# A change to a kernel

A Trainium2 kernel in raw Bass. Each change is traced through the code before it is run; then its result is given, and at the end why.

## The kernel

This version passes the check below. Parts that the changes do not touch are left out, as marked.

~~~python
import numpy as np
import concourse.bass as bass
from concourse import mybir
from contextlib import ExitStack
P = 128
F32 = mybir.dt.float32
ALU = mybir.AluOpType
ACT = mybir.ActivationFunctionType
# ... lines 9 to 14 stand in the diff
    if isinstance(value, int) and value <= 0:
        return
    eng.wait_ge(sem, value)
def slots(eng, n, lag, body):
    for s in range(lag):
        body(s)
    with eng.Fori(lag, n) as s:
        body(s)
    for s in range(n, n + lag):
        body(s)
# ... lines 25 to 27 left out
def inside(i, n):
    return not isinstance(i, int) or 0 <= i < n
def build(nc, x, W_in, W_z, conv_w, conv_b, dt_bias, A_log, D_param, norm_pre_w, norm_gated_w, W_out,
          w_router, w1, b1, w2, b2, c_in, wmod, consts, out):
    NB, T, D = x.shape
    NC = T // P
    NT = NB * NC
    NX = norm_gated_w.shape[0] // P
    DI = NX * P
    NH = A_log.shape[0]
    HD = DI // NH
    NBLK = NX + 2
    KC = conv_w.shape[1]
    NE, _, HID = w1.shape
    NK = HID // P
# ... lines 43 to 58 stand in the diff
            return ctx.enter_context(nc.sbuf_tensor(name, shape, dt))
        def pb(name, shape, dt=F32):
            return ctx.enter_context(nc.psum_tensor(name, shape, dt))
# ... lines 62 to 71 stand in the diff
        cst = sb("cst", [P, C["all"].stop])
        ident, triS, triI = cst[:, 0:P], cst[:, P:2 * P], cst[:, 2 * P:3 * P]
        ropeC, ropeS = cst[:, 3 * P:3 * P + T], cst[:, 3 * P + T:3 * P + 2 * T]
        ones = sb("ones", [P, P])
        eps = sb("eps", [P, 1])
        rows = sb("rows", [64, P])
# ... lines 78 to 88 left out
        wr_sb = sb("wr_sb", [P, NE])
        b2B = sb("b2B", [P, NE, P])
# ... lines 91 to 110 left out
        big = sb("big", [P, 8, T])
# ... lines 112 to 119 left out
        cth = [sb("cth_a", [P, T])[:, :], sb("cth_b", [P, T])[:, :]]
        rhsL = [big[:, 4, :], big[:, 5, :]]
        E4 = [big[:, 6, :], big[:, 7, :]]
        M4 = [sb("M4a", [P, NH * P]), sb("M4b", [P, NH * P])]
        xB = sb("xB", [P, NC, DI + P])
# ... lines 125 to 142 left out
        ms = sb("ms", [P, 2, 1])
# ... lines 144 to 177 stand in the diff
        xtT = yz[:, 0, :].rearrange("p (i d) -> p i d", i=2)
# ... lines 179 to 185 stand in the diff
        s_gd, s_gm, s_ge = sem("gate_diag"), sem("gate_mm"), sem("gate_evac")
# ... lines 187 to 200 left out
        b_sd, b_S, b_Y, b_yo, b_yd, b_ys, b_yz, b_ss = (sem("b_sdec"), sem("b_state"), sem("b_Y"), sem("b_yo"), sem("b_yd"),
# ... lines 202 to 225 stand in the diff
        CONV0, CONV1, CONV_T, CONV2 = -7, -6, -5, -4
# ... lines 227 to 249 left out
        def tiles(eng, stage):
            for u in range(-RING, RING):
                stage(u, u % RING)
            with eng.Fori(1, TILES // RING - 1) as j:
                for u in range(RING):
                    stage(RING * j + u, u)
            for t in range(TILES - RING, TILES + RING):
                stage(t, t % RING)
        def tile(t, u, lag):
# ... lines 259 to 265 stand in the diff
            return ap.unsqueeze(2).broadcast_to([P, NH, n])
# ... lines 267 to 271 left out
        def _(sp):
# ... lines 273 to 284 left out
            def fetch(b, par):
                wait(sp, b_z, NC * (b - 1))
                wait(sp, b_O, NC * (b - 1))
                for i, src in enumerate((hT, qT)):
                    sp.dma_start(hq[:, par, i, :], tokens(src, b)).then_inc(s_hq[par], 16)
# ... lines 290 to 294 left out
            sp.wait_ge(s_md, 16)
# ... lines 296 to 312 stand in the diff
                for k in range(TOPK):
                    sp.dma_start(res[:, b, k, :, :], res_d[k * NTOK + b * T:k * NTOK + (b + 1) * T, :].rearrange(
                        "(c p) d -> p c d", p=P)).then_inc(f_ld[b], 16)
            with sp.Fori(0, NB) as b:
                sp.wait_ge(f_x, b + 1)
                sp.dma_start(out[bass.ds(b, 1), :, :].rearrange("b (c p) d -> p (b c) d", p=P),
                             x_sb[:, bass.ds(b, 1), :, :].rearrange("p b c d -> p (b c) d")).then_inc(d_st, 16)
            sp.wait_ge(d_st, 16 * NB)
        @block.scalar
        def _(act):
# ... lines 323 to 335 left out
            nc.scalar.activation(negA[:, :], hb[:, NH:2 * NH], ACT.Exp).then_inc(s_pra, 1)
            for b in range(NB):
                act.wait_ge(s_gm, b + 1)
                for k in range(NX):
                    nc.scalar.activation(woB[:, b, k, :], bank[g_bank[b % 2]][:, k * P:(k + 1) * P],
                                         ACT.Copy, scale=cols[:, R_NG + k:R_NG + k + 1])
# ... lines 342 to 350 stand in the diff
            act.wait_ge(s_rl2, 1)
            nc.scalar.activation(rstd[:, :], lnv[:, :], ACT.Exp, scale=-0.5).then_inc(s_rs, 1)
# ... lines 353 to 380 left out
            def slot(b, par, c):
# ... lines 382 to 415 left out
                if i := at(b, par, c, -1):
                    k, _, _, cc = i
                    wait(act, b_L, k - 1)
                    for h in range(NH):
                        ins = nc.scalar.activation(rhsL[cc % 2][:, h * P:(h + 1) * P], triI, ACT.Copy,
                                                   scale=dtA[:, bass.ds(k, 1), h])
# ... lines 422 to 436 left out
            act.wait_ge(s_stc, 2)
# ... lines 438 to 459 stand in the diff
                    n, v = i
                    act.wait_ge(e_T, n + 1)
                    wait(act, e_h, n - 1)
                    nc.scalar.activation(xtT[:, v % 2, :], bank[2 + v % 2][:, 0:P], ACT.Copy).then_inc(e_Te, 1)
                if i := tile(t, u, 0):
                    t, u = i
                    act.wait_ge(e_h, t + 1)
                    wait(act, e_o, t - 1)
                    for k in range(NK):
                        ins = nc.scalar.activation(gT[:, u % 2, k * P:(k + 1) * P], bank[u % 2][:, k * P:(k + 1) * P],
# ... lines 470 to 480 stand in the diff
            nc.gpsimd.memset(eps[:, :], EPS).then_inc(s_one, 1)
# ... lines 482 to 491 left out
            def slot(b, par, c):
# ... lines 493 to 522 left out
                if i := at(b, par, c, LAG_T):
# ... lines 524 to 530 left out
                    nc.gpsimd.tensor_tensor(rg[:, q, :], ms[:, q, :], nhalf[:, :], ALU.pow).then_inc(b_rg, 1)
                if i := at(b, par, c, LAG_Y):
                    k, _, _, cc = i
                    pool.wait_ge(b_yd, k + 1)
# ... lines 535 to 561 stand in the diff
# ... lines 562 to 602 left out
# ... lines 603 to 610 stand in the diff
            ins.then_inc(s_gd, 1)
            def stats(b):
                for c in range(NC):
                    ins = nc.vector.bn_stats(st6[:, bass.ds(NC * b + c, 1), :].rearrange("p a m -> p (a m)"),
                                             x_sb[:, bass.ds(b, 1), c, :].rearrange("p b d -> p (b d)"))
                ins.then_inc(s_st, 1)
# ... lines 617 to 634 left out
            def normalise(b, xh):
                for c in range(NC):
                    ins = nc.vector.tensor_scalar(xh[:, c * P:(c + 1) * P],
                                                  x_sb[:, bass.ds(b, 1), c, :].rearrange("p b d -> p (b d)"),
                                                  mv[:, 0, bass.ds(NC * b + c, 1)],
                                                  rstd[:, bass.ds(NC * b + c, 1)], ALU.subtract, ALU.mult)
                return ins
# ... lines 642 to 667 left out
            def link(ins):
                chain[0] += 1
                ins.then_inc(s_link, 1)
                dve.wait_ge(s_link, chain[0])
# ... lines 672 to 757 left out
# ... lines 758 to 872 stand in the diff
                    n, v = i
                    e = dve.value_load(t_exp[0:1, bass.ds(n, 1)], min_val=0, max_val=NE - 1)
                    wait(dve, e_h, n - 1)
                    nc.vector.tensor_copy(w1c[:, v % 2, :], w1_sb[:, bass.ds(e, 1), :].rearrange("p e h -> p (e h)"))
# ... lines 877 to 900 stand in the diff
                nc.vector.tensor_tensor(x_sb[:, b, :, :], x_sb[:, b, :, :], r1, ALU.add).then_inc(f_x, 1)
        @block.tensor
        def _(pe):
            pe.wait_ge(s_cst, 16 * 6)
            nc.tensor.transpose(bank[0][:, 0:NR], rows[0:NR, :], ident[0:NR, 0:NR]).then_inc(s_pre, 1)
# ... lines 906 to 913 left out
            for j in range(6):
                mm = nc.tensor.matmul(bank[1][:, 64 + j * NB:64 + (j + 1) * NB], wmod_sb[:, j * P:(j + 1) * P], siluc[:, 1, :],
# ... lines 916 to 963 left out
            def slot(b, par, c):
# ... lines 965 to 1023 left out
                if i := at(b, par, c, LAG_O):
# ... lines 1025 to 1029 left out
                    for i in range(NX):
                        nc.tensor.matmul(bank[6][:, 2 * P:3 * P], ynT[:, cc % 2, i * P:(i + 1) * P],
                                         woB[:, bass.ds(kb, 1), i, :].rearrange("p b d -> p (b d)"),
                                         start=(i == 0), stop=(i == NX - 1))
# ... lines 1034 to 1066 stand in the diff
                    n, v = i
                    pe.wait_ge(e_ld[v], 16 * (nth(n, v, RING) + 1))
                    wait(pe, e_Te, n - 1)
                    nc.tensor.transpose(bank[2 + v % 2][:, 0:P], xt[:, v, 0:P], ident).then_inc(e_T, 1)
                if i := tile(t, u, 0):
# ... lines 1072 to 1075 left out
                    for k in range(NK):
                        mm = nc.tensor.matmul(bank[v % 2][:, k * P:(k + 1) * P], w1c[:, v % 2, k * P:(k + 1) * P], xtT[:, v % 2, :],
                                              start=True, stop=True)
                    mm.then_inc(e_h, 1)
                if i := tile(t, u, 1):
# ... lines 1081 to 1083 left out
                    for k in range(NK):
                        mm = nc.tensor.matmul(bank[4 + v % 2][:, 0:P], gT[:, v % 2, k * P:(k + 1) * P],
                                              w2c[:, v % 4, k * P:(k + 1) * P], start=(k == 0), stop=(k == NK - 1))
                    mm.then_inc(e_o, 1)
# ... lines 1088 to 1090 left out
NAMES = {"x": "L0_attn_x", "W_in": "L0_attn_W_in", "W_z": "L0_attn_W_zxbcdt", "conv_w": "L0_attn_conv_w",
         "conv_b": "L0_attn_conv_b", "dt_bias": "L0_attn_dt_bias", "A_log": "L0_attn_A_log", "D_param": "L0_attn_D_param",
# ... lines 1093 to 1128 stand in the diff
    from concourse.bass_utils import run_bass_kernel_spmd
# ... lines 1130 to 1137 left out
~~~

## The check

Each version is built for the chip and then run in the instruction-level simulator with its race detector on. The run must end, and the outputs must be finite and agree with the reference within bounds. A version can fail by a data race, a semaphore race, a deadlock, NaN or inf, wrong values, a read of memory that it has not written, or a refusal by the build. The simulator fills memory that was never written with NaN and refuses most reads of bytes that still belong to an earlier tile.

## Change 1, to the kernel above

~~~diff
--- before.py
+++ after.py
@@ -9,6 +9,7 @@
 AX = mybir.AxisListType.X
 EPS = 1e-5
 BIG = 1.0e30
+WHOLE = 12582912.0
 TOPK = 2
 I32, U32 = mybir.dt.int32, mybir.dt.uint32
 def wait(eng, sem, value):
@@ -43,16 +44,11 @@
     ZB, XB0, DT0 = 0, DI, DI + NBLK * P
     assert D == P and T == 512
     NTOK = NB * T
-    REG = NTOK + P
     RING = 8
-    TILES = -(-(TOPK * NTOK // P + NE - 1) // RING) * RING
-    NDUM = RING
-    RW = P + 2
-    RID, RWT = P, P + 1
-    assert TILES - TOPK * NTOK // P <= NDUM
-    C = layout(NB, NC, NE, TILES, NDUM)
-    rows_d = nc.dram_tensor("dispatched_rows", [NE * REG + NDUM * P, RW], F32, kind="Internal").ap()
-    res_d = nc.dram_tensor("expert_results", [TOPK * NTOK + (NE + NDUM) * P, P], F32, kind="Internal").ap()
+    TILES = -(-(TOPK * NT + NE - 1) // RING) * RING
+    C = layout(NB, NC, NE, TILES)
+    h2_d = nc.dram_tensor("second_layernorm_rows", [NTOK, P], F32, kind="Internal").ap()
+    res_d = nc.dram_tensor("expert_results", [TOPK * NTOK + TILES * P, P], F32, kind="Internal").ap()
     mod_d = nc.dram_tensor("modulation_rows", [2, NB, P], F32, kind="Internal").ap()
     with ExitStack() as ctx:
         def sb(name, shape, dt=F32):
@@ -62,10 +58,9 @@
         def sem(name):
             return ctx.enter_context(nc.semaphore(name))
         x_sb = sb("x_sb", [P, NB, NC, P])
-        hold = sb("hold", [P, NB * TOPK * NC * RW])
+        hold = sb("hold", [P, 2 * NB * T])
         qT = hold[:, 0:NB * T].rearrange("p (b t) -> p b t", b=NB)
         hT = hold[:, NB * T:2 * NB * T].rearrange("p (b t) -> p b t", b=NB)
-        xrow = hold[:, :].rearrange("p (b k c r) -> p b k c r", k=TOPK, c=NC, r=RW)
         res = hold[:, 0:2 * NB * T].rearrange("p (b k c d) -> p b k c d", k=TOPK, c=NC, d=P)
         w1_sb = sb("w1_sb", [P, NE, HID])
         w2_sb = sb("w2_sb", [P, NE, NK, P])
@@ -144,34 +139,38 @@
         rg = sb("rg", [P, 2, 1])
         nhalf = sb("nhalf", [P, 1])
         xo = sb("xo", [P, P])
-        xh2, xm, h2T = (big[:, 2 * i:2 * i + 2, :].rearrange("p b t -> p (b t)") for i in range(3))
-        NG = 2 * NC
+        xh2 = [big[:, 2 * i:2 * i + 2, :].rearrange("p b t -> p (b t)") for i in range(2)]
+        xm = [big[:, 4 + 2 * i:6 + 2 * i, :].rearrange("p b t -> p (b t)") for i in range(2)]
+        h2T = M4
         shB, scB = (xbcT[:, 0, 2 * i:2 * i + 2, :].rearrange("p k (a d) -> p (k a) d", d=P) for i in range(2))
-        lg = sb("lg", [P, NG, NE])
-        eq = sb("eq", [P, NG, NE])
-        rest = sb("rest", [P, NG, NE])
-        oh = sb("oh", [P, TOPK, NG, NE])
-        top = sb("top", [P, TOPK, NG])
-        pick = sb("pick", [P, TOPK, NG])
-        ex = sb("ex", [P, NG, NE + 1])
-        zsum = sb("zsum", [P, 2, NG])
-        chosen = sb("chosen", [P, NG, NE])
-        before = sb("before", [P, NG + 1, NE])
-        place = sb("place", [P, NG, NE])
-        where = sb("where", [P, TOPK, NG, NE])
-        posf = sb("posf", [P, TOPK, NG])
-        pos = sb("pos", [P, NB // 2, TOPK * NG], U32)
-        tick = sb("tick", [P, 1])
+        NP = 2 * NC
+        NA = NT * NE
+        def routed(i, n=1):
+            return hold[:, i * NA:(i + n) * NA].rearrange("p (a e) -> p a e", e=NE)
+        lg, eq, rest, chosen, place = (routed(i) for i in range(5))
+        oh, where = (hold[:, i * NA:(i + 2) * NA].rearrange("p (k a e) -> p k a e", k=TOPK, e=NE) for i in (5, 7))
+        scan = [routed(9), routed(10), hold[:, 11 * NA:12 * NA + NE].rearrange("p (a e) -> p a e", e=NE)]
+        ex = hold[:, 13 * NA:14 * NA + NT].rearrange("p (a e) -> p a e", e=NE + 1)
+        cells = hold[:, 15 * NA:15 * NA + TILES * NE]
+        isplace = hold[:, 18 * NA:18 * NA + 16 * P].rearrange("p (i d) -> p i d", d=P)
+        istile = hold[:, 26 * NA:26 * NA + 16 * TILES].rearrange("p (i n) -> p i n", n=TILES)
+        top = sb("top", [P, TOPK, NT])
+        pick = sb("pick", [P, NT])
+        zsum = sb("zsum", [P, NT])
+        wts = sb("wts", [P, TOPK, NT])
+        posf = sb("posf", [P, TOPK * NT])
+        plo = sb("plo", [P, TOPK * NT])
+        phi = sb("phi", [P, TOPK * NT])
         desc = sb("desc", [P, NE])
-        count = sb("count", [P, NE])
-        cmp_ = xB[0:1, 0:2, :].rearrange("p c d -> p (c d)")
-        tiles_e = sb("tiles_e", [1, NE])
-        ends_e = sb("ends_e", [1, NE])
-        tl = cth[0][0:1, 0:4 * TILES].rearrange("p (i n) -> p i n", i=4)
-        t_base = sb("t_base", [1, TILES], I32)
+        tiles_e = sb("tiles_e", [P, NE])
+        ends_e = sb("ends_e", [P, NE])
+        first_e = sb("first_e", [P, NE])
+        E_ = cth[0][:, 0:TILES]
+        tb, tsel = (cth[1][:, i * TILES:(i + 1) * TILES] for i in range(2))
         t_exp = sb("t_exp", [1, TILES], I32)
-        padpos = sb("padpos", [P, NE], U32)
-        xt = sb("xt", [P, RING, RW])
+        src_ix = sb("src_ix", [P, TILES], U32)
+        dst_ix = sb("dst_ix", [P, TILES], U32)
+        xt = sb("xt", [P, RING, P])
         w1c = big[:, 0:2, :]
         w2c = big[:, 2:6, :]
         gT = big[:, 6:8, :]
@@ -179,7 +178,6 @@
         b1c = sb("b1c", [P, 4, NK])
         b2c = M4[0][:, :].rearrange("p (i d) -> p i d", i=4)
         yt = M4[1][:, :].rearrange("p (i d) -> p i d", i=4)
-        idt = [sb(f"idt{i}", [P, 1], U32) for i in range(4)]
         bank = [pb(f"bank{i}", [P, 512]) for i in range(8)]
         s_cst, s_wts, s_x, s_moe = sem("constants_loaded"), sem("weights_loaded"), [sem(f"x_loaded_{b}") for b in range(NB)], sem("moe_weights_loaded")
         s_one, s_pre, s_prd, s_pra = sem("memsets_done"), sem("prep_pe"), sem("prep_dve"), sem("prep_act")
@@ -202,24 +200,20 @@
                                                         sem("b_ysum"), sem("b_yz"), sem("b_ss"))
         b_ms, b_rg, b_yT, b_yTe, b_O, b_xo, b_x2 = (sem("b_ms"), sem("b_rg"), sem("b_yT"), sem("b_yT_evac"), sem("b_out"),
                                                     sem("b_xo"), sem("b_x2"))
-        c_xh, c_T, c_ev, c_lg, c_le = (sem("c_normalised"), sem("c_transposed"), sem("c_columns"), sem("c_logits"),
-                                       sem("c_logits_read"))
         s_link = sem("softplus_link")
         s_mr2 = sem("mod_rows_product")
         s_mr, s_md, s_mb = sem("mod_rows"), sem("mod_rows_stored"), sem("mod_rows_spread")
-        s_dd, s_pd = sem("padding_ids"), sem("padding_tiles_stored")
-        c_row, c_link, c_exi, c_exp, c_cho, c_rk, c_pos = (sem("c_rows"), sem("c_link"), sem("c_exp_in"), sem("c_exp"),
-            sem("c_chosen"), sem("c_ranks"), sem("c_positions"))
-        c_xm, c_bef = sem("c_values"), sem("c_before")
-        c_sc = sem("c_scattered")
-        t_cnt, t_pad, t_tab, t_link, t_psc = (sem("t_counts"), sem("t_pad_ready"), sem("t_table"), sem("t_link"),
-                                              sem("t_padding_scattered"))
+        c_xh, c_sx, c_xm, c_T, c_ev, c_lg, c_h2 = (sem("c_normalised"), sem("c_scaled"), sem("c_shifted"), sem("c_transposed"),
+                                                   sem("c_columns"), sem("c_logits"), [sem(f"c_rows_stored_{g}") for g in range(NB // 2)])
+        c_link, c_exi, c_exp, c_cho, c_scan, c_rk, c_cnt = (sem("c_link"), sem("c_exp_in"), sem("c_exp"), sem("c_chosen"),
+                                                           sem("c_scanned"), sem("c_ranks"), sem("c_counts"))
+        t_pos, t_pl, t_tl, t_mm, t_src, t_tab = (sem("t_positions"), sem("t_isplace"), sem("t_istile"), sem("t_table_product"),
+                                                 sem("t_indices"), sem("t_experts"))
         e_ld = [sem(f"e_loaded_{i}") for i in range(RING)]
-        e_T, e_Te, e_w, e_h, e_g, e_o, e_y, e_id = (sem("e_transposed"), sem("e_columns"), sem("e_weights"), sem("e_hidden"),
-                                                    sem("e_gelu"), sem("e_out"), sem("e_weighted"), sem("e_ids"))
-        e_tk = sem("e_tick")
+        e_T, e_Te, e_w, e_h, e_g, e_o, e_y, e_b = (sem("e_transposed"), sem("e_columns"), sem("e_weights"), sem("e_hidden"),
+                                                    sem("e_gelu"), sem("e_out"), sem("e_result"), sem("e_bias"))
         e_sc = [sem(f"e_scattered_{i}") for i in range(4)]
-        f_ld, f_x, f_link, d_st = [sem(f"f_loaded_{b}") for b in range(NB)], sem("f_x"), sem("f_link"), sem("stored")
+        f_w, f_ld, f_x, f_link, d_st = sem("f_weighted"), [sem(f"f_loaded_{b}") for b in range(NB)], sem("f_x"), sem("f_link"), sem("stored")
         g_bank = (5, 7)
         block = ctx.enter_context(nc.Block())
         LAG_Y, LAG_T, LAG_O = 2, 3, 4
@@ -259,7 +253,6 @@
             return (t - lag, (u - lag) % RING) if inside(t - lag, TILES) else None
         def nth(t, u, ring):
             return t // ring if isinstance(t, int) else (t - u) * (RING // ring) // RING + u // ring
-        LINKS = 18 + NG - 1
         def by_head(ap):
             return ap.rearrange("p (h q) -> p h q", h=NH)
         def per_head(ap, n):
@@ -296,17 +289,10 @@
             sp.wait_ge(b_Y, NC * (NB - 1))
             for i, dst in enumerate((shB, scB)):
                 sp.dma_start(dst, mod_d[i:i + 1, :, :].broadcast_to([P, NB, P])).then_inc(s_mb, 16)
-            sp.wait_ge(t_tab, 1)
-            sp.wait_ge(c_sc, 16 * TOPK * NC * NB)
-            sp.wait_ge(t_psc, 16 * NE)
-            sp.wait_ge(s_pd, 16)
-            def load(t, u):
-                if i := tile(t, u, 0):
-                    t, u = i
-                    base = sp.value_load(t_base[0:1, bass.ds(t, 1)], min_val=0, max_val=NE * REG + (NDUM - 1) * P)
-                    wait(sp, e_y, t - RING + 1)
-                    sp.dma_start(xt[:, u, :], rows_d[bass.ds(base, P), :]).then_inc(e_ld[u], 16)
-            tiles(sp, load)
+            for g in range(NB // 2):
+                sp.wait_ge(c_xm, 2 * g + 2)
+                sp.dma_start(h2_d[g * NP * P:(g + 1) * NP * P, :].rearrange("(n p) d -> p n d", p=P),
+                             xm[g % 2].rearrange("p (n d) -> p n d", d=P)).then_inc(c_h2[g], 16)
             for i in range(4):
                 sp.wait_ge(e_sc[i], 16 * TILES // 4)
             for b in range(NB):
@@ -342,9 +328,6 @@
                 nc.scalar.activation(gbB[:, b, :], bank[g_bank[b % 2]][:, NX * P:(NX + 1) * P], ACT.Copy).then_inc(s_ge, 1)
             act.wait_ge(s_mr, 1)
             act.dma_start(mod_d.rearrange("i b d -> b i d"), modrow[:, :, :]).then_inc(s_md, 16)
-            act.wait_ge(s_dd, 1)
-            act.dma_start(rows_d[NE * REG:NE * REG + NDUM * P, :].rearrange("(n p) r -> p n r", p=P), xt[:, :, :]
-                          ).then_inc(s_pd, 16)
             act.wait_ge(s_one, 1)
             act.wait_ge(s_stc, 1)
             nc.scalar.activation(lnv[:, :], mv[:, 1, :], ACT.Ln, bias=eps[:, 0:1]).then_inc(s_rl2, 1)
@@ -438,22 +421,13 @@
             nc.scalar.activation(lnv[:, :], mv[:, 1, :], ACT.Ln, bias=eps[:, 0:1]).then_inc(s_rl2, 1)
             act.wait_ge(s_rl2, 2)
             nc.scalar.activation(rstd[:, :], lnv[:, :], ACT.Exp, scale=-0.5).then_inc(s_rs, 1)
-            def phase_c(s):
-                if inside(s, NB // 2):
-                    wait(act, c_lg, s)
-                    for i in range(2):
-                        act.wait_ge(c_T, 2 * s + i + 1)
-                        nc.scalar.activation(h2T[:, i * T:(i + 1) * T], bank[i][:, :], ACT.Copy).then_inc(c_ev, 1)
-                    act.wait_ge(c_xm, 2 * s + 2)
-                    for i in range(2):
-                        ins = nc.scalar.activation(xrow[:, bass.ds(2 * s + i, 1), :, :, 0:P].rearrange("p b k c d -> p (b k) c d"),
-                                                   xm[:, i * T:(i + 1) * T].rearrange("p (a c d) -> p a c d", a=1, c=NC
-                                                                                      ).broadcast_to([P, TOPK, NC, P]), ACT.Copy)
-                    ins.then_inc(c_row, 1)
-                if inside(s - 1, NB // 2):
-                    act.wait_ge(c_exi, s)
-                    nc.scalar.activation(ex[:, :, :], ex[:, :, :], ACT.Exp).then_inc(c_exp, 1)
-            slots(act, NB // 2, 1, phase_c)
+            for g in range(NB // 2):
+                for i in range(2):
+                    act.wait_ge(c_T, 2 * g + i + 1)
+                    wait(act, c_lg, g)
+                    nc.scalar.activation(h2T[i][:, :], bank[i][:, :], ACT.Copy).then_inc(c_ev, 1)
+            act.wait_ge(c_exi, 2)
+            nc.scalar.activation(ex, ex, ACT.Exp).then_inc(c_exp, 1)
             act.preload_act_table(ACT.Gelu_apprx_tanh)
             def gelus(t, u):
                 if i := tile(t, u, -1):
@@ -470,11 +444,15 @@
                                                    ACT.Gelu_apprx_tanh, bias=b1c[:, u % 4, k:k + 1])
                     ins.then_inc(e_g, 1)
             tiles(act, gelus)
+            for b in range(NB):
+                act.wait_ge(f_ld[b], 16 * TOPK)
+                for c in range(NC):
+                    ins = nc.scalar.activation(res[:, b, 0, c, :], res[:, b, 0, c, :], ACT.Copy,
+                                               scale=wts[:, 0, NC * b + c:NC * b + c + 1])
+                ins.then_inc(f_w, 1)
         @block.gpsimd
         def _(pool):
             nc.gpsimd.memset(ones[:, :], 1.0)
-            nc.gpsimd.memset(before[:, :, :], 0.0)
-            nc.gpsimd.memset(xt[:, :, :], 0.0)
             nc.gpsimd.memset(nhalf[:, :], -0.5)
             for e in range(NE):
                 nc.gpsimd.memset(desc[:, e:e + 1], float(NE - e))
@@ -535,27 +513,34 @@
                     wait(pool, b_yz, k)
                     nc.gpsimd.tensor_tensor(ys[:, :], yo[:, :], yd[:, :], ALU.add).then_inc(b_ys, 1)
             phase_b(pool, slot)
+            pool.wait_ge(s_mb, 32)
             for g in range(NB // 2):
-                pool.wait_ge(c_pos, g + 1)
-                pool.wait_ge(c_row, g + 1)
-                for n in range(TOPK * NG):
-                    k, b, c = n // NG, 2 * g + n % NG // NC, n % NC
-                    nc.gpsimd.indirect_dma_start(rows_d, bass.IndirectOffsetOnAxis(pos[:, g, n:n + 1], 0),
-                                                 xrow[:, b, k, c, :], None).then_inc(c_sc, 16)
-            pool.wait_ge(t_pad, 1)
-            for e in range(NE):
-                nc.gpsimd.indirect_dma_start(rows_d, bass.IndirectOffsetOnAxis(padpos[:, e:e + 1], 0), xt[:, e, :], None
-                                             ).then_inc(t_psc, 16)
-            def store(t, u):
-                if i := tile(t, u, 1):
-                    n, v = i
-                    pool.wait_ge(e_id, n + 1)
+                for i in range(2):
+                    pool.wait_ge(c_xh, 2 * g + i + 1)
+                    x3 = xh2[g % 2][:, i * T:(i + 1) * T].rearrange("p (c d) -> p c d", d=P)
+                    nc.gpsimd.tensor_tensor(x3, x3, scB[:, 2 * g + i:2 * g + i + 1, :].broadcast_to([P, NC, P]), ALU.mult
+                                            ).then_inc(c_sx, 1)
+            pool.wait_ge(t_pos, 1)
+            for i in range(TOPK * NT):
+                wait(pool, t_mm, i // 8 - 1)
+                ins = nc.gpsimd.tensor_scalar(istile[:, i % 16, :], cst[:, C["tile"]], phi[:, i:i + 1],
+                                              cst[:, C["ids"]][:, i:i + 1], ALU.is_equal, ALU.mult)
+                if i % 8 == 7:
+                    ins.then_inc(t_tl, 1)
+            for g in range(NB // 2):
+                pool.wait_ge(c_h2[g], 16)
+            pool.wait_ge(t_src, 1)
+            AHEAD = 4
+            for t in range(TILES + AHEAD):
+                if t < TILES:
+                    wait(pool, e_T, t - RING + 1)
+                    nc.gpsimd.indirect_dma_start(xt[:, t % RING, :], None, h2_d,
+                                                 bass.IndirectOffsetOnAxis(src_ix[:, t:t + 1], 0)).then_inc(e_ld[t % RING], 16)
+                if t >= AHEAD:
+                    n = t - AHEAD
                     pool.wait_ge(e_y, n + 1)
-                    wait(pool, e_tk, n)
-                    nc.gpsimd.tensor_tensor(tick[:, :], nhalf[:, :], nhalf[:, :], ALU.add).then_inc(e_tk, 1)
-                    nc.gpsimd.indirect_dma_start(res_d, bass.IndirectOffsetOnAxis(idt[v % 4][:, 0:1], 0), yt[:, v % 4, :], None
-                                                 ).then_inc(e_sc[v % 4], 16)
-            tiles(pool, store)
+                    nc.gpsimd.indirect_dma_start(res_d, bass.IndirectOffsetOnAxis(dst_ix[:, n:n + 1], 0), yt[:, n % 4, :], None
+                                                 ).then_inc(e_sc[n % 4], 16)
         @block.vector
         def _(dve):
             dve.wait_ge(s_pre, 1)
@@ -603,8 +588,6 @@
             dve.wait_ge(s_mr2, 1)
             nc.vector.tensor_copy(modrow[:, 0, :], bank[6][0:NB, 0:P])
             nc.vector.tensor_scalar(modrow[:, 1, :], bank[6][0:NB, P:2 * P], 1.0, None, ALU.add).then_inc(s_mr, 1)
-            dve.wait_ge(s_one, 1)
-            nc.vector.tensor_copy(xt[:, :, RID], cst[:, C["dumid"]]).then_inc(s_dd, 1)
             for dst, g in ((gad, 2), (gbd, 5)):
                 ins = nc.vector.tensor_tensor(dst[:, :, :], ident.unsqueeze(1).broadcast_to([P, NB, P]),
                                               mod[:, g, :].unsqueeze(2).broadcast_to([P, NB, P]), ALU.mult)
@@ -758,115 +741,101 @@
             mean_var(2)
             dve.wait_ge(s_rs, 2)
             dve.wait_ge(s_mb, 32)
-            def route(b):
-                n = [0]
-                def link(ins):
-                    n[0] += 1
-                    ins.then_inc(c_link, 1)
-                    dve.wait_ge(c_link, LINKS * b + n[0])
-                def bc(a):
-                    return a.unsqueeze(2).broadcast_to([P, NG, NE])
-                dsc = desc[:, :].unsqueeze(1).broadcast_to([P, NG, NE])
-                def first_of(src, i):
-                    link(nc.vector.tensor_reduce(top[:, i, :], src, AX, ALU.max))
-                    link(nc.vector.tensor_tensor(eq[:, :, :], src, bc(top[:, i, :]), ALU.is_equal))
-                    link(nc.vector.tensor_tensor(eq[:, :, :], eq[:, :, :], dsc, ALU.mult))
-                    link(nc.vector.tensor_reduce(pick[:, i, :], eq[:, :, :], AX, ALU.max))
-                    link(nc.vector.tensor_tensor(oh[:, i, :, :], eq[:, :, :], bc(pick[:, i, :]), ALU.is_equal))
-                dve.wait_ge(c_lg, b + 1)
-                nc.vector.tensor_copy(lg[:, :, :].rearrange("p c e -> p (c e)"), bank[2][:, 0:NG * NE]).then_inc(c_le, 1)
-                dve.wait_ge(c_le, b + 1)
-                first_of(lg[:, :, :], 0)
-                link(nc.vector.scalar_tensor_tensor(out=rest[:, :, :], in0=oh[:, 0, :, :], scalar=-BIG, in1=lg[:, :, :],
-                                                    op0=ALU.mult, op1=ALU.add))
-                first_of(rest[:, :, :], 1)
-                nc.vector.tensor_tensor(chosen[:, :, :], oh[:, 0, :, :], oh[:, 1, :, :], ALU.add).then_inc(c_cho, 1)
-                nc.vector.tensor_tensor(ex[:, :, NE], top[:, 1, :], top[:, 0, :], ALU.subtract)
-                nc.vector.tensor_tensor(ex[:, :, 0:NE], lg[:, :, :], bc(top[:, 0, :]), ALU.subtract).then_inc(c_exi, 1)
-                dve.wait_ge(c_cho, b + 1)
-                for i in range(NG):
-                    ins = nc.vector.tensor_tensor(before[:, i + 1, :], before[:, i, :], chosen[:, i, :], ALU.add)
-                    if i < NG - 1:
-                        link(ins)
-                ins.then_inc(c_bef, 1)
-                dve.wait_ge(c_exp, b + 1)
-                link(nc.vector.tensor_reduce(zsum[:, 0, :], ex[:, :, 0:NE], AX, ALU.add))
-                link(nc.vector.reciprocal(zsum[:, 1, :], zsum[:, 0, :]))
-                def column(k, i):
-                    return xrow[:, bass.ds(2 * b, 2), k, :, i]
-                def halves(a):
-                    return a.rearrange("p (b c) -> p b c", b=2)
-                nc.vector.tensor_copy(column(0, RWT), halves(zsum[:, 1, :]))
-                nc.vector.tensor_tensor(column(1, RWT), halves(ex[:, :, NE]), halves(zsum[:, 1, :]), ALU.mult)
-                for k in range(TOPK):
-                    ins = nc.vector.tensor_copy(column(k, RID), cst[:, C["ids"]].rearrange("p (b n) -> p b n", b=NB)[
-                        :, bass.ds(2 * b, 2), k * NC:(k + 1) * NC])
-                link(ins)
-                dve.wait_ge(c_rk, b + 1)
-                link(nc.vector.tensor_copy(before[:, 0, :], before[:, NG, :]))
-                link(nc.vector.tensor_tensor(place[:, :, :], bank[3][:, 0:NG * NE].rearrange("p (c e) -> p c e", e=NE),
-                                             cst[:, C["region"]].unsqueeze(1).broadcast_to([P, NG, NE]), ALU.add))
-                for k in range(TOPK):
-                    ins = nc.vector.tensor_tensor(where[:, k, :, :], oh[:, k, :, :], place[:, :, :], ALU.mult)
-                link(ins)
-                nc.vector.tensor_reduce(posf[:, :, :].rearrange("p k c -> p (k c)"),
-                                        where[:, :, :, :].rearrange("p k c e -> p (k c) e"), AX, ALU.add).then_inc(c_link, 1)
-                n[0] += 1
-                assert n[0] == LINKS, n[0]
-                dve.wait_ge(c_link, LINKS * (b + 1))
-                nc.vector.tensor_copy(pos[:, bass.ds(b, 1), :].rearrange("p b n -> p (b n)"),
-                                      posf[:, :, :].rearrange("p k c -> p (k c)")).then_inc(c_pos, 1)
-            def phase_c(s):
-                if inside(s, NB // 2):
-                    wait(dve, c_T, 2 * s)
-                    wait(dve, c_row, s)
+            for g in range(NB // 2 + 1):
+                if g < NB // 2:
+                    wait(dve, c_xm, 2 * g - 2)
                     for i in range(2):
-                        normalise(2 * s + i, xh2[:, i * T:(i + 1) * T]).then_inc(c_xh, 1)
-                    x3, m3 = (a.rearrange("p (b c d) -> p b c d", b=2, c=NC) for a in (xh2, xm))
+                        normalise(2 * g + i, xh2[g % 2][:, i * T:(i + 1) * T]).then_inc(c_xh, 1)
+                if g > 0:
                     for i in range(2):
-                        dve.wait_ge(c_xh, 4 * s + i + 1)
-                        nc.vector.tensor_tensor(x3[:, i], x3[:, i], scB[:, bass.ds(2 * s + i, 1), :].broadcast_to([P, NC, P]),
-                                                ALU.mult).then_inc(c_xh, 1)
-                    for i in range(2):
-                        dve.wait_ge(c_xh, 4 * s + i + 3)
-                        ins = nc.vector.tensor_tensor(m3[:, i], x3[:, i], shB[:, bass.ds(2 * s + i, 1), :].broadcast_to(
-                            [P, NC, P]), ALU.add).then_inc(c_xm, 1)
-                    dve.wait_ge(c_xm, 2 * s + 2)
-                if inside(s - 1, NB // 2):
-                    route(s - 1)
-            slots(dve, NB // 2, 1, phase_c)
+                        b, part = 2 * (g - 1) + i, slice(i * T, (i + 1) * T)
+                        dve.wait_ge(c_sx, b + 1)
+                        wait(dve, c_T, b - 3)
+                        if g > 2:
+                            dve.wait_ge(c_h2[g - 3], 16)
+                        nc.vector.tensor_tensor(xm[(g - 1) % 2][:, part].rearrange("p (c d) -> p c d", d=P),
+                                                xh2[(g - 1) % 2][:, part].rearrange("p (c d) -> p c d", d=P),
+                                                shB[:, b:b + 1, :].broadcast_to([P, NC, P]), ALU.add).then_inc(c_xm, 1)
             nlink = [0]
             def link(ins):
                 nlink[0] += 1
-                ins.then_inc(t_link, 1)
-                dve.wait_ge(t_link, nlink[0])
-            dve.wait_ge(t_cnt, 1)
-            link(nc.vector.tensor_copy(count[:, :], bank[2][:, 64:64 + NE]))
-            nc.vector.tensor_tensor(padpos[:, :], count[:, :], cst[:, C["padpos"]], ALU.add)
-            dve.wait_ge(s_pd, 16)
-            nc.vector.tensor_copy(xt[:, :, RID], cst[:, C["padid"]]).then_inc(t_pad, 1)
-            def wide(ap, n, e):
-                return ap.unsqueeze(1).broadcast_to([1, n, e])
-            def long(ap, n, e):
-                return ap.unsqueeze(2).broadcast_to([1, n, e])
-            def cells(n, e):
-                return cmp_[0:1, 0:n * e].rearrange("p (n e) -> p n e", e=e)
-            tile_no, E_, start, base = cst[0:1, C["tile"]], tl[:, 0, :], tl[:, 1, :], tl[:, 2, :]
-            link(nc.vector.tensor_tensor(cells(NE, NT), long(count[0:1, :], NE, NT), wide(cst[0:1, C["steps"]], NE, NT), ALU.is_gt))
-            link(nc.vector.tensor_reduce(tiles_e[:, :], cells(NE, NT), AX, ALU.add))
-            link(nc.vector.tensor_tensor(cells(NE, NE), cst[0:1, C["upto"]].rearrange("p (n e) -> p n e", e=NE),
-                                         wide(tiles_e[:, :], NE, NE), ALU.mult))
-            link(nc.vector.tensor_reduce(ends_e[:, :], cells(NE, NE), AX, ALU.add))
-            link(nc.vector.tensor_tensor(cells(TILES, NE), long(tile_no, TILES, NE), wide(ends_e[:, :], TILES, NE), ALU.is_ge))
-            link(nc.vector.tensor_reduce(E_, cells(TILES, NE), AX, ALU.add))
-            link(nc.vector.tensor_tensor(cells(TILES, NE), cells(TILES, NE), wide(tiles_e[:, :], TILES, NE), ALU.mult))
-            link(nc.vector.tensor_reduce(start, cells(TILES, NE), AX, ALU.add))
-            link(nc.vector.tensor_tensor(base, tile_no, start, ALU.subtract))
-            link(nc.vector.tensor_scalar(base, base, float(P), None, ALU.mult))
-            link(nc.vector.scalar_tensor_tensor(out=base, in0=E_, scalar=float(REG), in1=base, op0=ALU.mult, op1=ALU.add))
-            nc.vector.tensor_copy(t_base[:, :], base)
-            link(nc.vector.tensor_scalar(E_, E_, float(NE - 1), None, ALU.min))
-            nc.vector.tensor_copy(t_exp[:, :], E_).then_inc(t_tab, 1)
+                ins.then_inc(c_link, 1)
+                dve.wait_ge(c_link, nlink[0])
+            def bc(a):
+                return a.unsqueeze(2).broadcast_to([P, a.shape[1], NE])
+            def per_expert(a, n):
+                return a.unsqueeze(1).broadcast_to([P, n, NE])
+            def first_of(src, i):
+                link(nc.vector.tensor_reduce(top[:, i, :], src, AX, ALU.max))
+                link(nc.vector.tensor_tensor(eq, src, bc(top[:, i, :]), ALU.is_equal))
+                link(nc.vector.tensor_tensor(eq, eq, per_expert(desc[:, :], NT), ALU.mult))
+                link(nc.vector.tensor_reduce(pick[:, :], eq, AX, ALU.max))
+                link(nc.vector.tensor_tensor(oh[:, i, :, :], eq, bc(pick[:, :]), ALU.is_equal))
+            dve.wait_ge(c_lg, NB // 2)
+            link(nc.vector.tensor_copy(hold[:, 0:NA], bank[2][:, 0:NA]))
+            first_of(lg, 0)
+            nc.vector.tensor_tensor(ex[:, :, 0:NE], lg, bc(top[:, 0, :]), ALU.subtract).then_inc(c_exi, 1)
+            link(nc.vector.scalar_tensor_tensor(out=rest, in0=oh[:, 0, :, :], scalar=-BIG, in1=lg, op0=ALU.mult, op1=ALU.add))
+            first_of(rest, 1)
+            nc.vector.tensor_tensor(ex[:, :, NE], top[:, 1, :], top[:, 0, :], ALU.subtract).then_inc(c_exi, 1)
+            link(nc.vector.tensor_tensor(chosen, oh[:, 0, :, :], oh[:, 1, :, :], ALU.add))
+            src, reach, step = chosen, 1, 0
+            while reach < NT:
+                dst = scan[2][:, 1:, :] if 2 * reach >= NT else scan[step % 2]
+                nc.vector.tensor_copy(dst[:, 0:reach, :], src[:, 0:reach, :])
+                if 2 * reach >= NT:
+                    nc.vector.memset(scan[2][:, 0:1, :], 0.0)
+                ins = nc.vector.tensor_tensor(dst[:, reach:, :], src[:, reach:, :], src[:, 0:NT - reach, :], ALU.add)
+                if 2 * reach >= NT:
+                    ins.then_inc(c_scan, 1)
+                else:
+                    link(ins)
+                src, reach, step = dst, 2 * reach, step + 1
+            dve.wait_ge(c_exp, 1)
+            link(nc.vector.tensor_reduce(zsum[:, :], ex[:, :, 0:NE], AX, ALU.add))
+            link(nc.vector.reciprocal(wts[:, 0, :], zsum[:, :]))
+            nc.vector.tensor_tensor(wts[:, 1, :], ex[:, :, NE], wts[:, 0, :], ALU.mult)
+            dve.wait_ge(c_rk, 1)
+            steps = cells[:, 0:NE * NT].rearrange("p (e n) -> p e n", n=NT)
+            upto = cells[:, 0:NE * NE].rearrange("p (n e) -> p n e", e=NE)
+            link(nc.vector.tensor_copy(first_e[:, :], bank[3][:, NA:NA + NE]))
+            link(nc.vector.tensor_tensor(steps, first_e[:, :].unsqueeze(2).broadcast_to([P, NE, NT]),
+                                         cst[:, C["steps"]].unsqueeze(1).broadcast_to([P, NE, NT]), ALU.is_gt))
+            link(nc.vector.tensor_reduce(tiles_e[:, :], steps, AX, ALU.add))
+            link(nc.vector.tensor_tensor(upto, cst[:, C["upto"]].rearrange("p (n e) -> p n e", e=NE),
+                                         per_expert(tiles_e[:, :], NE), ALU.mult))
+            link(nc.vector.tensor_reduce(ends_e[:, :], upto, AX, ALU.add))
+            link(nc.vector.tensor_tensor(first_e[:, :], ends_e[:, :], tiles_e[:, :], ALU.subtract))
+            link(nc.vector.tensor_scalar(first_e[:, :], first_e[:, :], float(P), -1.0, ALU.mult, ALU.add))
+            link(nc.vector.tensor_tensor(place, bank[3][:, 0:NA].rearrange("p (a e) -> p a e", e=NE),
+                                         per_expert(first_e[:, :], NT), ALU.add))
+            for k in range(TOPK):
+                ins = nc.vector.tensor_tensor(where[:, k, :, :], oh[:, k, :, :], place, ALU.mult)
+            link(ins)
+            link(nc.vector.tensor_reduce(posf[:, :], where[:, :, :, :].rearrange("p k a e -> p (k a) e"), AX, ALU.add))
+            link(nc.vector.tensor_scalar(phi[:, :], posf[:, :], -(P - 1) / 2.0, 1.0 / P, ALU.add, ALU.mult))
+            link(nc.vector.tensor_scalar(phi[:, :], phi[:, :], WHOLE, None, ALU.add))
+            link(nc.vector.tensor_scalar(phi[:, :], phi[:, :], -WHOLE, None, ALU.add))
+            nc.vector.scalar_tensor_tensor(out=plo[:, :], in0=phi[:, :], scalar=-float(P), in1=posf[:, :], op0=ALU.mult,
+                                           op1=ALU.add).then_inc(t_pos, 1)
+            dve.wait_ge(t_pos, 1)
+            for i in range(TOPK * NT):
+                wait(dve, t_mm, i // 8 - 1)
+                ins = nc.vector.tensor_scalar(isplace[:, i % 16, :], cst[:, C["lane"]], plo[:, i:i + 1], None, ALU.is_equal)
+                if i % 8 == 7:
+                    ins.then_inc(t_pl, 1)
+            spans = cells.rearrange("p (n e) -> p n e", e=NE)
+            link(nc.vector.tensor_tensor(spans, bc(cst[:, C["tile"]]), per_expert(ends_e[:, :], TILES), ALU.is_ge))
+            link(nc.vector.tensor_reduce(E_, spans, AX, ALU.add))
+            nc.vector.tensor_scalar(t_exp[:, :], E_[0:1, :], float(NE - 1), None, ALU.min).then_inc(t_tab, 1)
+            dve.wait_ge(t_mm, TOPK * NT // 8)
+            link(nc.vector.tensor_copy(tb, bank[4][:, 0:TILES]))
+            link(nc.vector.scalar_tensor_tensor(out=tsel, in0=tb, scalar=0.0, in1=cst[:, C["nobody"]], op0=ALU.is_equal, op1=ALU.mult))
+            link(nc.vector.scalar_tensor_tensor(out=tsel, in0=tb, scalar=-1.0, in1=tsel, op0=ALU.add, op1=ALU.add))
+            link(nc.vector.tensor_copy(dst_ix[:, :], tsel))
+            link(nc.vector.tensor_scalar(tsel, tb, NTOK + 0.5, -float(NTOK), ALU.is_ge, ALU.mult))
+            link(nc.vector.scalar_tensor_tensor(out=tsel, in0=tb, scalar=-1.0, in1=tsel, op0=ALU.add, op1=ALU.add))
+            nc.vector.tensor_scalar(src_ix[:, :], tsel, 0.0, None, ALU.max).then_inc(t_src, 1)
             dve.wait_ge(t_tab, 1)
             def experts(t, u):
                 if i := tile(t, u, -1):
@@ -877,24 +846,22 @@
                     wait(dve, e_o, n - 3)
                     nc.vector.tensor_copy(w2c[:, v % 4, :], w2_sb[:, bass.ds(e, 1), :, :].rearrange("p e k d -> p (e k d)"))
                     nc.vector.tensor_copy(b1c[:, v % 4, :], cols[:, bass.ds(NK * e + R_B1, NK)]).then_inc(e_w, 1)
-                    dve.wait_ge(e_ld[v], 16 * (nth(n, v, RING) + 1))
                     wait(dve, e_y, n - 3)
-                    nc.vector.tensor_scalar(b2c[:, v % 4, :], b2B[:, bass.ds(e, 1), :].rearrange("p e d -> p (e d)"),
-                                            xt[:, v, RWT:RWT + 1], None, ALU.mult)
-                    wait(dve, e_sc[v % 4], 16 * nth(n, v, 4))
-                    nc.vector.tensor_copy(idt[v % 4][:, :], xt[:, v, RID:RID + 1]).then_inc(e_id, 1)
+                    nc.vector.tensor_copy(b2c[:, v % 4, :], b2B[:, bass.ds(e, 1), :].rearrange("p e d -> p (e d)")).then_inc(e_b, 1)
                 if i := tile(t, u, 1):
                     n, v = i
                     dve.wait_ge(e_o, n + 1)
-                    dve.wait_ge(e_id, n + 1)
+                    dve.wait_ge(e_b, n + 1)
                     wait(dve, e_sc[v % 4], 16 * nth(n, v, 4))
-                    nc.vector.scalar_tensor_tensor(out=yt[:, v % 4, :], in0=bank[4 + v % 2][:, 0:P], scalar=xt[:, v, RWT:RWT + 1],
-                                                   in1=b2c[:, v % 4, :], op0=ALU.mult, op1=ALU.add).then_inc(e_y, 1)
+                    nc.vector.tensor_tensor(yt[:, v % 4, :], bank[4 + v % 2][:, 0:P], b2c[:, v % 4, :], ALU.add).then_inc(e_y, 1)
             tiles(dve, experts)
             for b in range(NB):
-                dve.wait_ge(f_ld[b], 16 * TOPK)
+                dve.wait_ge(f_w, b + 1)
                 r0, r1 = res[:, b, 0, :, :], res[:, b, 1, :, :]
-                nc.vector.tensor_tensor(r0, r0, r1, ALU.add).then_inc(f_link, 1)
+                for c in range(NC):
+                    ins = nc.vector.scalar_tensor_tensor(out=r0[:, c, :], in0=r1[:, c, :], scalar=wts[:, 1, NC * b + c:NC * b + c + 1],
+                                                         in1=r0[:, c, :], op0=ALU.mult, op1=ALU.add)
+                ins.then_inc(f_link, 1)
                 dve.wait_ge(f_link, 2 * b + 1)
                 nc.vector.tensor_tensor(r1, r0, gbB[:, b:b + 1, :].broadcast_to([P, NC, P]), ALU.mult).then_inc(f_link, 1)
                 dve.wait_ge(f_link, 2 * b + 2)
@@ -1034,33 +1001,31 @@
                     nc.tensor.matmul(bank[6][:, 3 * P:4 * P], hq[:, kpar, 1, cc * P:(cc + 1) * P], tokens(gad, kb),
                                      start=True, stop=True).then_inc(b_O, 1)
             phase_b(pe, slot)
-            def phase_c(s):
-                if inside(s, NB // 2):
-                    for i in range(2):
-                        pe.wait_ge(c_xm, 2 * s + i + 1)
-                        wait(pe, c_ev, 2 * s + i - 1)
-                        for c in range(NC):
-                            mm = nc.tensor.transpose(bank[i][:, c * P:(c + 1) * P],
-                                                     xm[:, i * T + c * P:i * T + (c + 1) * P], ident)
-                        mm.then_inc(c_T, 1)
-                    wait(pe, c_le, s)
-                    for n in range(NG):
-                        pe.wait_ge(c_ev, 2 * s + n // NC + 1)
-                        mm = nc.tensor.matmul(bank[2][:, n * NE:(n + 1) * NE], h2T[:, n * P:(n + 1) * P], wr_sb[:, :],
-                                              start=True, stop=True)
-                    mm.then_inc(c_lg, 1)
-                if inside(s - 1, NB // 2):
-                    pe.wait_ge(c_cho, s)
-                    wait(pe, c_pos, s - 1)
-                    pe.wait_ge(c_bef, s)
-                    nc.tensor.matmul(bank[3][:, 0:NG * NE], triI, chosen[:, :, :].rearrange("p c e -> p (c e)"),
-                                     start=True, stop=False)
-                    mm = nc.tensor.matmul(bank[3][:, 0:NG * NE], ones[:, :],
-                                          before[:, 0:NG, :].rearrange("p c e -> p (c e)"), start=False, stop=True)
-                    mm.then_inc(c_rk, 1)
-            slots(pe, NB // 2, 1, phase_c)
-            pe.wait_ge(c_pos, NB // 2)
-            nc.tensor.matmul(bank[2][:, 64:64 + NE], ones[:, :], before[:, 0, :], start=True, stop=True).then_inc(t_cnt, 1)
+            for g in range(NB // 2):
+                for i in range(2):
+                    pe.wait_ge(c_xm, 2 * g + i + 1)
+                    wait(pe, c_ev, 2 * g + i - 1)
+                    for c in range(NC):
+                        mm = nc.tensor.transpose(bank[i][:, c * P:(c + 1) * P],
+                                                 xm[g % 2][:, i * T + c * P:i * T + (c + 1) * P], ident)
+                    mm.then_inc(c_T, 1)
+                for n in range(NP):
+                    pe.wait_ge(c_ev, 2 * g + n // NC + 1)
+                    mm = nc.tensor.matmul(bank[2][:, (g * NP + n) * NE:(g * NP + n + 1) * NE],
+                                          h2T[n // NC][:, n % NC * P:(n % NC + 1) * P], wr_sb[:, :], start=True, stop=True)
+                mm.then_inc(c_lg, 1)
+            pe.wait_ge(c_scan, 1)
+            nc.tensor.matmul(bank[3][:, 0:NA], triI, hold[:, 3 * NA:4 * NA], start=True, stop=False)
+            nc.tensor.matmul(bank[3][:, 0:NA], ones[:, :], hold[:, 11 * NA:12 * NA], start=False, stop=True)
+            nc.tensor.matmul(bank[3][:, NA:NA + NE], ones[:, :], scan[2][:, NT, :], start=True, stop=True).then_inc(c_rk, 1)
+            for i in range(TOPK * NT):
+                if i % 8 == 0:
+                    pe.wait_ge(t_pl, i // 8 + 1)
+                    pe.wait_ge(t_tl, i // 8 + 1)
+                mm = nc.tensor.matmul(bank[4][:, 0:TILES], isplace[:, i % 16, :], istile[:, i % 16, :],
+                                      start=(i == 0), stop=(i == TOPK * NT - 1))
+                if i % 8 == 7:
+                    mm.then_inc(t_mm, 1)
             pe.wait_ge(s_moe, 32)
             def experts(t, u):
                 if i := tile(t, u, -1):
@@ -1093,36 +1058,31 @@
          "norm_pre_w": "L0_attn_norm_pre_w", "norm_gated_w": "L0_attn_norm_gated_w", "W_out": "L0_attn_W_out",
          "w_router": "L0_ffn_w_router", "w1": "L0_ffn_w1", "b1": "L0_ffn_b1", "w2": "L0_ffn_w2", "b2": "L0_ffn_b2",
          "c_in": "L0_c", "wmod": "L0_wmod"}
-def layout(NB, NC, NE, TILES, NDUM):
+def layout(NB, NC, NE, TILES):
     T, parts, at = NC * P, {}, 3 * P
-    for name, n in (("cos", T), ("sin", T), ("ids", NB * TOPK * NC), ("region", NE), ("padpos", NE), ("padid", NE),
-                    ("dumid", NDUM), ("tile", TILES), ("steps", NB * NC), ("upto", NE * NE)):
+    for name, n in (("cos", T), ("sin", T), ("ids", TOPK * NB * NC), ("lane", P), ("tile", TILES), ("nobody", TILES),
+                    ("steps", NB * NC), ("upto", NE * NE)):
         parts[name] = slice(at, at + n)
         at += n
     parts["all"] = slice(0, at)
     return parts
 def constants(NB, T, NE):
-    NC, NTOK = T // P, NB * T
-    NT, REG = NB * NC, NTOK + P
-    NDUM = 8
+    NTOK, NT = NB * T, NB * T // P
     TILES = -(-(TOPK * NT + NE - 1) // 8) * 8
     k, l = np.arange(P)[:, None], np.arange(P)[None, :]
     inv_freq = np.float32(1.0) / np.float32(10000.0) ** (np.arange(0, 8, 2, dtype=np.float32) / np.float32(8))
     ang = (np.arange(T, dtype=np.float32)[None, :] * inv_freq.astype(np.float32)[:, None]).astype(np.float32)
     cos = np.tile(np.cos(ang), (P // 4, 1))
     sin = np.tile(np.concatenate([-np.sin(ang), np.sin(ang)]), (P // 8, 1))
-    b, h, c = (a.reshape(1, -1) for a in np.meshgrid(np.arange(NB), np.arange(TOPK), np.arange(NC), indexing="ij"))
-    e = np.arange(NE)[None, :]
+    e = np.arange(NE)
     def rows(a):
         return np.broadcast_to(a, (P, a.shape[-1]))
     parts = [k == l, k > l, k <= l, cos, sin,
-             h * NTOK + b * T + c * P + k,
-             rows(e * REG - 1),
-             e * REG + k,
-             TOPK * NTOK + e * P + k,
-             TOPK * NTOK + NE * P + np.arange(NDUM)[None, :] * P + k,
-             rows(np.arange(TILES)[None, :]), rows(P * np.arange(NT)[None, :]),
-             rows((e[0][None, :] <= e[0][:, None]).reshape(1, -1))]
+             1 + P * np.arange(TOPK * NT)[None, :] + k,
+             rows(l), rows(np.arange(TILES)[None, :]),
+             1 + TOPK * NTOK + P * np.arange(TILES)[None, :] + k,
+             rows(P * np.arange(NT)[None, :]),
+             rows((e[None, :] <= e[:, None]).reshape(1, -1))]
     return np.concatenate(parts, axis=1).astype(np.float32)
 def kernel(**inputs):
     import concourse.bacc as bacc
~~~

### Trace

1. Diff, in order.
- New constant `WHOLE`. `TILES` restated; `rows_d` replaced by `h2_d`; `res_d` resized.
- `hold` becomes 2·NB·T columns, and the routing arrays become views of it. `xh2` and `xm` are pairs over `big`; `h2T = M4`.
- New `wts`, `plo`, `phi`, `src_ix`, `dst_ix`; `xt` narrows to P; `idt` goes. The semaphore list changes.
- SP: the tile loads go, four stores to `h2_d` come. ACT: padding DMA and row copies go, evacuation to `h2T`, one Exp, and a final scale by `wts` come.
- Pool: scale product, `istile`, gathers and scatters in one loop. The memsets of `before` and `xt` go.
- DVE: `s_one` wait and `dumid` copy go; shift, one global routing pass, `isplace`, index tables, changed expert and final stages.
- PE: static transposes and logits, a rank product in bank 3, a table product in bank 4. `layout` and `constants` change.

2. Do the `hold` views fit? `c_exi` is waited at 2 and the views suggest NB=8, NE=8; T=512 gives NC=4, NT=32, NA=256, TILES=72, and 8192 columns. `scan[2]` takes 2816..3080, `ex` 3328..3616 (32·9=288), `cells` 3840..4416, `isplace` 4608..6656, `istile` 6656..7808. None overlap and the end is below 8192. Bank 3 uses 264 columns, bank 4 uses 72. The fixed buffers shrink: the old separate routing arrays exceed the new small ones plus 168 more constant columns. No space question remains for these values.

3. Does anything still read `qT`/`hT` when DVE first writes `hold[:, 0:NA]`? That copy follows `dve.wait_ge(c_lg, NB // 2)`, and PE issues the logits after `phase_b(pe, slot)`, which consumes `hq`. The fetches are finished by then.

4. `big` ring. `normalise` at g=0 writes big 0:2, at g=1 big 2:4; shifts write big 4:6, then 6:8. Entry is after `dve.wait_ge(s_rs, 2)`, which follows the second statistics, hence the last phase-B output. At g=2 `xh2[0]` is rewritten after c_xm ≥ 2, both shifts of group 0, each itself after `c_sx`. At g=3, b=4 waits c_T ≥ 1 and `c_h2[0]`; b=5 waits c_T ≥ 2. At g=4, b=6 waits c_T ≥ 3 and `c_h2[1]`. Transposition and store of the old half are both covered.

5. Stores of groups 2 and 3 read big 4:8, where `w2c` slots 2, 3 and `gT` later land; DVE never waits on `c_h2[2]` or `c_h2[3]`. A race? At n=0 and n=1 DVE writes `w2c` rows big[2] and big[3] only. At n=2 it first does `wait(dve, e_h, n - 1)`, value 1. PE's hidden product 0 needs the transpose, which needs `e_ld[0]`, a gather that Pool issues after `pool.wait_ge(c_h2[g], 16)` for every g. `gT` is written after `e_h`. The path closes it, by one tile.

6. Phase C on PE and ACT. Transpose of half j waits c_ev ≥ j-1, so bank j%2 is free. ACT waits c_T ≥ 2g+i+1 and c_lg ≥ g before rewriting `h2T[i]`. PE's logits of g-1 precede transposes of g on its queue, so there is no cycle. `M4` becomes `b2c` and `yt` only after `c_lg` 4.

7. Routing. Each `first_of` step links. `ex` columns get two increments, and ACT waits `c_exi` 2, including the write of column NE. DVE reads after `c_exp`. The scan with reach 1, 2, 4, 8, 16 goes to scan[0], [1], [0], [1], [2][:,1:], 32 rows each; row 0 is zeroed before the add that increments `c_scan`. The add is last on the strictly FIFO VectorE queue, and the unlinked copy and memset stand before it.

8. Rank values. `triI` gives inclusive lane counts, `ones` times rows 0..31 adds earlier token tiles, and row 32 gives totals. In bank 3 the totals use `start=True` on other columns after the first group stopped; the Trainium skill's PSUM page says this clears bits, not data. `first_e` becomes 128·(ends-tiles)-1, so place is zero-based. At place 128q+r the shifted quotient is q+(r-63.5)/128, within 0.497 of q, and adding and removing `WHOLE` rounds to q; the sum is written out between the two, as separate linked instructions. `plo` = r.

9. Table. `istile` slot i%16: i=16 waits t_mm ≥ 1, which frees slots 0–7; i=24 waits 2; i=56 waits 6. `isplace` has the same waits. PE group 7 waits t_pl and t_tl at 8. Sixty-four products accumulate in bank 4 with one start. Entry = 1 + k·4096 + 128a + lane, an integer up to 8192; column k·NT+a matches `ids`. DVE reads after t_mm 8.

10. Indices. Empty cells give `nobody`-1 = 8192+128·tile+lane, below the 17408 rows of `res_d`, unique. Filled cells give tb-1; the source subtracts 4096 for tb ≥ 4096.5 and is clamped at 0. `cth[1]` holds 144 columns, within 512, and is written once all other engines have left phase B. Both index tables precede `t_src`.

11. Expert loop. Pool load t=8 waits e_T ≥ 1; only PE now reads `xt`, so `e_T` suffices. At t=40 it loads with e_T ≥ 33 and stores tile 36 after e_y ≥ 37. That output needs loads only to 38, already issued, and scatters to tile 32, also issued. The last, t=75, stores tile 71. Each `e_sc` gets 18 increments of 16, matching `16 * TILES // 4`. Bank 4 is rewritten by the output of tile 0 only after `e_w`-side and gather dependencies behind DVE's `tb` read.

12. `t_exp` has `t_tab` before `value_load`. `b2c` is signalled by `e_b`, waited before `yt`. Scatter waits `e_y`; rewriting `yt` waits `e_sc`.

13. Final. SP loads `res` over `hold` after all `e_sc`; every routing reader lies before `t_src`. ACT scales r0 after `f_ld`, DVE waits `f_w` b+1, then `f_link` runs 2b+1, 2b+2.

14. The removed `dve.wait_ge(s_one, 1)`: what else leaned on it? `desc` is now behind `c_sx`, which Pool raises after its memsets. Whether PE's gate product has its own wait for `ones` lies in lines left out; the printed lines give no failure. `xt` no longer needs a memset: the gather fills all P columns.

15. Pool operands are all SBUF: `phi`, `cst`, `scB`, with `s_mb` 32 waited. The gather mirrors the scatter's argument order, with out first and the offset on the input.

16. Weighing: no fault found. The riskiest new access is the store from `xm` against `w2c`/`gT`, closed by the waits on `e_h` (DVE's `wait(dve, e_h, n - 1)` for `w2c`, ACT's `act.wait_ge(e_h, t + 1)` for `gT`) through the gather. The residue is the hidden `s_one` wait on PE and builder details. A pass is forecast.

Verdict before the run: it passes the check (chance of passing: 82 in 100).

### Result

The version passed the check.

## Why change 1 passed

A near version produced NaN or inf:

~~~text
NonfiniteError: expert_results has 2304 nan elements, 3.515625%
~~~

From that version to this one:

~~~diff
--- before.py
+++ after.py
@@ -10,5 +10,5 @@
 EPS = 1e-5
 BIG = 1.0e30
-WHOLE = 8388608.0
+WHOLE = 12582912.0
 TOPK = 2
 I32, U32 = mybir.dt.int32, mybir.dt.uint32
~~~

The fragile place is rounding `phi` to a whole tile number. For places 0 to 63 the quotient (place − 63.5)/128 is negative, down to −0.496. `WHOLE = 12582912.0` is 1.5·2^23, so the sum stays between 2^23 and 2^24, where fp32 values are 1 apart, and the quotient rounds to 0.

With 8388608.0, which is 2^23, the sum with a negative quotient falls below 2^23, where values are 0.5 apart. Places 0 to 31 (−0.496 to −0.254) become −0.5; places 32 to 63 still reach 0. A `phi` of −0.5 equals no entry of `cst[:, C["tile"]]`, so `istile` is all zero for those 32 assignments and tile 0 has no source for lanes 0 to 31. Those lanes are sent to padding rows by `C["nobody"]`, and the real rows of `res_d` are never written.

The message fits: 2304 elements are 18 rows of 128, and 3.515625% makes the whole 65536 elements, or 512 rows, the size of one `res_d` load for one `b` and `k`. Likely 18 of the 32 missing rows lie in the first such load; the message does not name it. The deciding rule is fp32 spacing, read from the constant and the two `WHOLE` adds; the Trainium skill gives VectorE's compute as fp32.

On a chip. No chip run of this version is shown, and a pass in the simulator leaves that open.

The trace in hindsight. The forecast was right. Step 8 decided it: the quotient of place 128q+r lies within 0.497 of q, and "adding and removing `WHOLE` rounds to q". It did not test the negative quotients of tile 0 or say why this constant suits them, and step 16 ranked the `xm` store as riskiest instead. Step 2 took NB=8 and NE=8 as suggested sizes, and step 14 left open a PE wait for `ones` in lines not printed. The pass settles, in the simulator, the doubts about the gather's operands and the removed `s_one` wait.

To carry over. When a change rounds by adding and subtracting a large fp32 constant, check the spacing on both sides of it over the whole input range, negative values included: 2^23 has half-unit spacing just below it, 1.5·2^23 does not.
